# A change to a kernel

A Trainium2 kernel in raw Bass. Each change is traced through the code before it is run; then its result is given, and at the end why.

## The inputs

From the reference program:

~~~python
kernel_name = 'mk_prb_d1_jaxref_r8_ecc7ff'
_drawn_inputs = setup_inputs
def setup_inputs(seed: int=0):
    np.random.seed(seed)
    _w = jnp.asarray
    def _L0_attn_setup():
        import jax, jax.numpy as jnp
        import numpy as np
        D_MODEL = 256
        N_HEADS = 16
        N_KV = 4
        GROUP = N_HEADS // N_KV
        D_K = D_MODEL // N_HEADS
        D_V = D_MODEL // N_KV
        THETA = 10000.0
        Q_DIM = N_HEADS * D_K
        K_DIM = N_KV * D_K
        V_DIM = N_KV * D_V
        def _apply_rope(t, sin, cos):
            half = t.shape[-1] // 2
            x1, x2 = (t[..., :half], t[..., half:])
            rot = jnp.concatenate([-x2, x1], axis=-1)
            return t * cos + rot * sin
        key = jax.random.key(seed)
        k1, k2, k3 = jax.random.split(key, 3)
        x = jax.random.normal(k1, (2, 256, D_MODEL), dtype=jnp.float32)
        W_attn = jax.random.normal(k2, (D_MODEL, Q_DIM + K_DIM + V_DIM), dtype=jnp.float32) * 0.02
        W_out = jax.random.normal(k3, (N_HEADS * D_V, D_MODEL), dtype=jnp.float32) * 0.02
        b_out = jnp.zeros((D_MODEL,), dtype=jnp.float32)
        return {'x': x, 'W_attn': W_attn, 'W_out': W_out, 'b_out': b_out}
    _L0_attn_in = _L0_attn_setup()
    def _L0_ffn_setup():
        import jax, jax.numpy as jnp
        import numpy as np
        H, I, E, K = (256, 512, 8, 2)
        B, S = (1, 256)
        def _silu_mul(gu):
            d = gu.shape[-1] // 2
            return jax.nn.silu(gu[..., :d]) * gu[..., d:]
        key = jax.random.key(seed)
        ks = jax.random.split(key, 6)
        w_scale = 0.02
        return {'x': jax.random.normal(ks[0], (B, S, H), jnp.float32), 'gate_w': jax.random.normal(ks[1], (H, E), jnp.float32) * w_scale, 'base_gate_up': jax.random.normal(ks[2], (H, 2 * I), jnp.float32) * w_scale, 'base_down': jax.random.normal(ks[3], (I, H), jnp.float32) * w_scale, 'expert_gate_up': jax.random.normal(ks[4], (E, H, 2 * I), jnp.float32) * w_scale, 'expert_down': jax.random.normal(ks[5], (E, I, H), jnp.float32) * w_scale}
    _L0_ffn_in = _L0_ffn_setup()
    _d = {'L0_attn_x': _L0_attn_in['x'], 'L0_attn_W_attn': _L0_attn_in['W_attn'], 'L0_attn_W_out': _L0_attn_in['W_out'], 'L0_attn_b_out': _L0_attn_in['b_out'], 'L0_ffn_gate_w': _L0_ffn_in['gate_w'], 'L0_ffn_base_gate_up': _L0_ffn_in['base_gate_up'], 'L0_ffn_base_down': _L0_ffn_in['base_down'], 'L0_ffn_expert_gate_up': _L0_ffn_in['expert_gate_up'], 'L0_ffn_expert_down': _L0_ffn_in['expert_down']}
    _x0 = _d['L0_attn_x']
    _d['L0_attn_x'] = jax.random.normal(jax.random.fold_in(jax.random.key(seed), 1), (2, 1024, 256), dtype=_x0.dtype)
    del _x0
    return _d
def setup_inputs(seed=0):
    import zlib
    import numpy as np
    out = dict(_drawn_inputs(seed))
    spreads = {'L0_attn_b_out': (0.0, 0.789)}
    factors = {'L0_attn_W_attn': 8.0,
     'L0_attn_W_out': 8.0,
     'L0_ffn_gate_w': 3.873,
     'L0_ffn_expert_gate_up': 3.336,
     'L0_ffn_expert_down': 3.34,
     'L0_ffn_base_gate_up': 8.0,
     'L0_ffn_base_down': 8.0}
    for name, (base, spread) in spreads.items():
        noise = np.random.default_rng([zlib.crc32(name.encode()), seed]).standard_normal(out[name].shape)
        drawn = base * np.exp(spread * noise) if base else spread * noise
        out[name] = jnp.asarray(drawn.astype(out[name].dtype))
    for name, factor in factors.items():
        out[name] = (out[name] * factor).astype(out[name].dtype)
    return out
~~~

## The kernel

This version passes the check below. Parts that the changes do not touch are left out, as marked.

~~~python
from contextlib import ExitStack
import concourse.bass as bass
import concourse.mybir as mybir
P = 128
B, L, D = 2, 1024, 256
NH, NKV, DK, DV = 16, 4, 16, 64
E, I = 8, 512
TOK = B * L
NT = TOK // P
TB = L // P
KC = D // P
IC = I // P
NHK = NH + NKV
QK_COLS = NHK * DK
VG_COLS = NKV * DV + E
# ... lines 16 to 22 stand in the diff
GROUPS = B * NKV
QH = 512
QT = QH // P
UNITS = GROUPS * 2 * (L // QH)
EPS = 1e-5
SCALE = DK ** -0.5
C_ID, C_TRI, C_COS, C_SIN = 0, 128, 256, 384
# ... lines 30 to 33 left out
def build(nc, x, w_attn, w_out, b_out, gate_w, base_gu, base_dn, exp_gu, exp_dn, consts, out):
    F32, F32R, I32 = mybir.dt.float32, mybir.dt.float32r, mybir.dt.int32
    ALU, ACT, AX = mybir.AluOpType, mybir.ActivationFunctionType, mybir.AxisListType
    ds = bass.ds
    ctx = ExitStack()
# ... lines 39 to 44 stand in the diff
        yd = nc.dram_tensor("yd", (ROWS, D), F32, kind="Internal").ap()
        qd = nc.dram_tensor("qd", ((GROUPS + 1) * 2 * L, P), F32, kind="Internal").ap()
        kd = nc.dram_tensor("kd", ((GROUPS // 2 + 1) * L, 2 * ST), F32, kind="Internal").ap()
        vd = nc.dram_tensor("vd", ((GROUPS // 2 + 1) * L, 2 * DV), F32, kind="Internal").ap()
        cd = nc.dram_tensor("cd", ((UNITS + 1) * P, QH), F32, kind="Internal").ap()
        cst = sb("cst", [P, C_ALL])
        zero = sb("zero", [P, D])
        ones = sb("ones", [P, P])
        bias = sb("bias", [P, D])
        ident = cst[:, C_ID:C_ID + P]
        tri = cst[:, C_TRI:C_TRI + P]
# ... lines 56 to 66 stand in the diff
        ctx_nrm = big[:, 13312:14336].rearrange("p (r q) -> p r q", r=2)
        den = big[:, 14336:14848]
        rden = big[:, 14848:15360]
        y_pick = big[:, 15360:15360 + NT * 2 * D].rearrange("p (t s d) -> p t s d", t=NT, s=2)
        ct = big[:, 23552:27648].rearrange("p (r c q) -> p r c q", r=4, c=8)
        mid = sb("mid", [P, 4608])
        xs = mid[:, 0:NT * D].rearrange("p (t d) -> p t d", d=D)
# ... lines 74 to 84 stand in the diff
        rope_b = wrk[:, 3712:4352].rearrange("p (r h c) -> p r h c", r=2, h=NHK)
        roped = wrk[:, 4352:4992].rearrange("p (r h c) -> p r h c", r=2, h=NHK)
# ... lines 87 to 93 stand in the diff
        fy = wrk[:, 2560:2560 + 2 * D].rearrange("p (r d) -> p r d", r=2)
        fa = wrk[:, 3072:3072 + 2 * D].rearrange("p (r d) -> p r d", r=2)
        fb = wrk[:, 3584:3584 + 2 * D].rearrange("p (r d) -> p r d", r=2)
        xt_in = sb("xt_in", [P, 2, D])
        xT = sb("xT", [P, 2, D])
# ... lines 99 to 106 left out
        r_eq = sb("r_eq", [P, NT * E * E])
# ... lines 108 to 111 left out
        wts = sb("wts", [P, 4, NT])
        cum = sb("cum", [P, 2, 8 + NT, E])
        cumt = sb("cumt", [P, 2, 4 + E])
        ntl = sb("ntl", [P, E])
        slotf = sb("slotf", [P, NT, E])
# ... lines 117 to 128 stand in the diff
        s_bn, s_mv, s_veps, s_std, s_rstd = sem("bn_done"), sem("mv_done"), sem("veps_done"), sem("std_done"), sem("rstd_done")
        a_xn = sem("a_xn_ready")
        a_xl = sem("a_xn_tile")
        a_xtp, a_xt = sem("a_xT_in_psum"), sem("a_xT_ready")
        a_qk, a_vg = sem("a_qk_in_psum"), sem("a_vg_in_psum")
        a_vev = sem("a_v_evacuated")
        a_ra, a_rb = sem("a_rope_cos"), sem("a_rope_sin")
        a_ro, a_hi, a_lo = sem("a_roped"), sem("a_high_part"), sem("a_low_part")
        a_qst = [sem(f"a_qkv_stored{i}") for i in range(2)]
        r_ch, r_sel, r_cnt, r_d, r_e, r_pos = sem("r_chain"), sem("r_selected"), sem("r_counted"), sem("r_diff"), sem("r_exp"), sem("r_pos_ready")
        s_disp = sem("rows_dispatched")
        f_xl = [sem(f"f_x_loaded{i}") for i in range(2)]
        f_xtp, f_xt = sem("f_xT_in_psum"), sem("f_xT_ready")
        f_g, f_u, f_th, f_s, f_h = sem("f_gate_in_psum"), sem("f_up_in_psum"), sem("f_tanh"), sem("f_gate_silu"), sem("f_hidden")
        f_htp, f_ht, f_y, f_ye = sem("f_hT_in_psum"), sem("f_hT_ready"), sem("f_y_in_psum"), sem("f_y_evacuated")
        f_ys = [sem(f"f_y_stored{i}") for i in range(2)]
        t_q = [sem(f"t_q_loaded{i}") for i in range(4)]
        t_k, t_v = sem("t_k_loaded"), [sem(f"t_v_loaded{i}") for i in range(2)]
# ... lines 147 to 179 left out
        FILL_AGO = [3, 2, 4, 3, 3, 2, 4, 3]
        def misc_of(lu, slot):
            return [n for l, n in BODY if l == lu and SLOT[n] == slot]
# ... lines 183 to 195 stand in the diff
            sp.dma_start(cst[:, :], consts).then_inc(s_cst, 16)
            xv = x.rearrange("b (t p) d -> p (b t) d", p=P)
            for j in range(4):
                sp.dma_start(xs[:, 4 * j:4 * j + 4, :], xv[:, 4 * j:4 * j + 4, :]).then_inc(s_x[j], 16)
            sp.dma_start(w_in[:, :, 0:QK_COLS + NKV * DV], w_attn.rearrange("(k p) n -> p k n", p=P)).then_inc(s_win, 16)
            sp.dma_start(w_in[:, :, QK_COLS + NKV * DV:], gate_w.rearrange("(k p) n -> p k n", p=P)).then_inc(s_win, 16)
            sp.dma_start(bias[:, :], b_out.partition_broadcast(P)).then_inc(s_bias, 16)
            for b in range(B):
# ... lines 204 to 206 left out
                with sp.Fori(0, TB // 2) as i:
                    for h in range(2):
# ... lines 209 to 211 left out
                        sp.dma_start(vb[ds(row, P), :, :], v_out[:, h, :].rearrange("p (c d) -> p c d", c=NKV // 2)).then_inc(a_qst[h], 16)
# ... lines 213 to 278 left out
            for t in range(NT):
                b, tb = divmod(t, TB)
                half, q0 = divmod(tb, QT)
# ... lines 282 to 291 left out
                sp.dma_start(ct[:, t % 4, :, :], src[half, :, :, q0 * P:(q0 + 1) * P]).then_inc(o_ct[t % 4], 16)
# ... lines 293 to 297 left out
        def _(pool):
            nc.gpsimd.memset(zero[:, :], 0.0).then_inc(s_mem, 1)
            nc.gpsimd.memset(ones[:, :], 1.0).then_inc(s_mem, 1)
            nc.gpsimd.memset(stack[:, :, :, MCOL:], 0.0).then_inc(s_mem, 1)
            pool.wait_ge(s_mem, 3)
# ... lines 303 to 309 stand in the diff
                nc.gpsimd.tensor_scalar(xt_in[:, t, :], xs[:, t, :], 1.0, 0.0, ALU.mult, ALU.add).then_inc(a_xl, 1)
            for b in range(B):
                with pool.Fori(0, TB // 2 - b) as i:
                    for h in range(2):
# ... lines 314 to 316 left out
                        nc.gpsimd.tensor_tensor(xt_in[:, h:h + 1, :], xs[:, ds(t + 2, 1), :], zero[:, :].unsqueeze(1), ALU.add).then_inc(a_xl, 1)
                        pool.wait_ge(a_hi, 2 * t + 2)
                        nc.gpsimd.tensor_tensor(stack[:, h, 0:NH, 2 * DK:3 * DK].bitcast(F32R), roped[:, h, 0:NH, :],
                                                stack[:, h, 0:NH, 0:DK], ALU.subtract).then_inc(a_lo, 1)
                        nc.gpsimd.tensor_tensor(stack[:, h, NH:, DK:2 * DK].bitcast(F32R), roped[:, h, NH:, :],
                                                stack[:, h, NH:, 0:DK], ALU.subtract).then_inc(a_lo, 1)
            for t in (NT - 2, NT - 1):
                h = t % 2
                pool.wait_ge(a_hi, 2 * t + 2)
                nc.gpsimd.tensor_tensor(stack[:, h, 0:NH, 2 * DK:3 * DK].bitcast(F32R), roped[:, h, 0:NH, :],
                                        stack[:, h, 0:NH, 0:DK], ALU.subtract).then_inc(a_lo, 1)
                nc.gpsimd.tensor_tensor(stack[:, h, NH:, DK:2 * DK].bitcast(F32R), roped[:, h, NH:, :],
                                        stack[:, h, NH:, 0:DK], ALU.subtract).then_inc(a_lo, 1)
# ... lines 330 to 341 stand in the diff
            nc.gpsimd.memset(k_nat[:, :, 2 * ST:], 0.0).then_inc(t_kpad, 1)
            nc.gpsimd.memset(v_nat[:, 1, :, :], 0.0).then_inc(t_set, 1)
            pool.wait_ge(f_y, NF)
            nc.gpsimd.memset(acc[:, 1, :, :, :], 1.0).then_inc(t_set, 1)
            pool.sem_inc(t_add, 6)
            with pool.Fori(0, UNITS // 8) as it:
                for lu in range(8):
                    u2 = lu % 2
                    for a, (first, kt) in enumerate([(0, 1), (2, 3), (None, 4), (None, 5), (None, 6), (None, 7)]):
                        pool.wait_ge(t_e, at(it, lu, 8, kt + 3))
                        o = acc[:, u2, a % 2, :, :]
                        if first is None:
                            pool.wait_ge(t_add, at(it, lu, 6, 6 + a - 1))
                            nc.gpsimd.tensor_tensor(o, o, probs[:, kt, :, :], ALU.add).then_inc(t_add, 1)
                        else:
# ... lines 357 to 361 left out
                            nc.gpsimd.tensor_tensor(o, probs[:, first, :, :], probs[:, kt, :, :], ALU.add).then_inc(t_add, 1)
            for h in range(2):
                pool.wait_ge(f_ys[h], YS_ALL[h])
            for t in range(NT):
                for s in range(2):
                    pool.indirect_dma_start(y_pick[:, t, s, :], None, yd,
                                            bass.IndirectOffsetOnAxis(ap=pos[:, s, t:t + 1], axis=0)).then_inc(o_y[t % 4], 16)
                if t >= 3:
# ... lines 370 to 381 stand in the diff
                act.sem_inc(t_cst[h], 16)
                act.sem_inc(o_st[h], 16)
            act.sem_inc(t_e, 2)
            act.sem_inc(t_pv, 5)
            act.sem_inc(t_nrm, 2)
            def std_of(q):
                act.wait_ge(s_veps, q + 1)
# ... lines 389 to 397 stand in the diff
            def a_xT_out(t, h):
                act.wait_ge(a_xtp, t + 1)
                act.wait_ge(a_vg, t + 1)
                nc.scalar.activation(xT[:, h, :], bank[5 * h][:, 0:D], ACT.Copy).then_inc(a_xt, 1)
            def a_out(t, h, stored):
# ... lines 403 to 405 left out
                nc.scalar.activation(lg[:, ds(t, 1), :], bank[3 + h][:, NKV * DV:VG_COLS].unsqueeze(1), ACT.Copy).then_inc(a_vev, 1)
                act.wait_ge(a_ro, t + 3)
                nc.scalar.activation(stack[:, h, 0:NH, 0:2 * DK].rearrange("p h (c k) -> p h c k", c=2).bitcast(F32R),
                                     roped[:, h, 0:NH, :].unsqueeze(2).to_broadcast([P, NH, 2, DK]), ACT.Copy).then_inc(a_hi, 1)
                nc.scalar.activation(stack[:, h, NH:, 0:4 * DK].rearrange("p h (c k) -> p h c k", c=2)[:, :, :, 0:DK].bitcast(F32R),
                                     roped[:, h, NH:, :].unsqueeze(2).to_broadcast([P, NKV, 2, DK]), ACT.Copy).then_inc(a_hi, 1)
            a_xT_out(0, 0)
            for q in range(4):
                if q in (1, 2):
                    std_of(q + 1)
                with act.Fori(0, 2 - q // 3) as i:
                    for h in range(2):
# ... lines 418 to 423 stand in the diff
            act.dma_start(qd[GROUPS * 2 * L:, :].rearrange("(k p) d -> p k d", p=P),
                          zero[:, 0:P].unsqueeze(1).to_broadcast([P, 2 * L // P, P])).then_inc(s_zero, 16)
            act.dma_start(kd[GROUPS // 2 * L:, :].rearrange("(k p) d -> p k d", p=P),
                          zero[:, 0:2 * ST].unsqueeze(1).to_broadcast([P, L // P, 2 * ST])).then_inc(s_zero, 16)
            act.dma_start(vd[GROUPS // 2 * L:, :].rearrange("(k p) d -> p k d", p=P),
# ... lines 429 to 441 stand in the diff
            tanh(0, 0)
            ev_xT(1, 1)
            def act_step(n, h):
                tanh(n, h)
                ev_hT(n - 1, 1 - h)
                act.wait_ge(f_u, n)
                ev_xT(n + 1, 1 - h)
            for n in range(1, 5):
                act_step(n, n % 2)
                if n == 3:
                    act.wait_ge(r_d, 1)
                    nc.scalar.activation(wts[:, 1, :], wts[:, 0, :], ACT.Exp).then_inc(r_e, 1)
# ... lines 454 to 465 stand in the diff
            def ev_misc(it, lu, name):
                act.wait_ge(t_misc, misc_index(it, lu, name) + 1)
                if name == "T1":
                    dst = QT1[:, (lu + 3) % 2, :]
# ... lines 470 to 478 left out
                nc.scalar.activation(dst, ps_misc, ACT.Copy).then_inc(t_miscev, 1)
            ADDS = [1, 1, 2, 2, 3, 4, 5, 6]
            def act_gap(n, gap):
                item, _ = gaps.get((n, gap), ((0, 0), None))
                if isinstance(item[1], str):
# ... lines 484 to 497 stand in the diff
                    for m in range(4):
                        for name in misc_of(lu, 2 * m):
                            ev_misc(it, lu, name)
# ... lines 501 to 506 left out
                        if m == 0:
                            act.wait_ge(t_pv, at(it, lu, 8, 8))
                            act.wait_ge(t_nrm, at(it, lu, 1, 1))
                            nc.scalar.activation(ctx_raw[:, (lu + 1) % 2, :], ps_ctx, ACT.Copy).then_inc(t_cev, 1)
# ... lines 511 to 525 left out
        def _(dve):
            def layer_norm(q):
                tiles = range(4 * q, 4 * q + 4)
# ... lines 529 to 545 left out
            dve.wait_ge(s_cst, 16)
            for q in range(4):
                if q in (1, 2):
                    layer_norm(q + 1)
                with dve.Fori(0, 2) as i:
                    for h in range(2):
# ... lines 552 to 557 left out
                        sn = sinT[:, ds(tb, 1), :].to_broadcast([P, NHK, DK])
                        nc.vector.tensor_tensor(rope_a[:, h, :, :], qk, cs, ALU.mult).then_inc(a_ra, 1)
                        nc.vector.tensor_tensor(rope_b[:, h, :, 0:H2], qk[:, :, H2:], sn[:, :, 0:H2], ALU.mult).then_inc(a_rb, 1)
                        nc.vector.tensor_tensor(rope_b[:, h, :, H2:], qk[:, :, 0:H2], sn[:, :, H2:], ALU.mult).then_inc(a_rb, 1)
                        dve.wait_ge(a_ra, t + 1)
# ... lines 563 to 568 stand in the diff
            def gate_up(n, h):
# ... lines 570 to 578 stand in the diff
            steps = [0]
            def link(ins):
                steps[0] += 1
                ins.then_inc(r_ch, 1)
                dve.wait_ge(r_ch, steps[0])
            dve.wait_ge(a_vev, NT)
            dve.wait_ge(s_mem, 7)
# ... lines 586 to 589 left out
            c_end, x_end = 0, 1
# ... lines 591 to 621 left out
            def route_tiles():
# ... lines 623 to 629 left out
                for sh in (1, 2, 4):
                    link(V.tensor_tensor(cumt[:, 1 - s2, 4:], cumt[:, s2, 4:], cumt[:, s2, 4 - sh:4 + E - sh], ALU.add))
                    s2 = 1 - s2
            def route_experts():
                cm2 = r_eq[:, 0:XTILES * E].rearrange("p (k e) -> p k e", e=E)
# ... lines 635 to 641 stand in the diff
                link(V.tensor_tensor(slotf[:, :, :], cum[:, c_end, 8:, :], tmp[:, :, :], ALU.subtract))
                link(V.tensor_tensor(slotf[:, :, :], slotf[:, :, :], pre, ALU.add))
                link(V.tensor_tensor(slotf[:, :, :], slotf[:, :, :], ntl[:, :].unsqueeze(1).to_broadcast([P, NT, E]), ALU.add))
            def route_positions():
                for s in range(2):
                    link(V.tensor_tensor(tmp[:, :, :], sel[:, s, :, :], slotf[:, :, :], ALU.mult))
                    link(V.tensor_reduce(posf[:, s, :], tmp[:, :, :], AX.X, ALU.add))
# ... lines 649 to 656 stand in the diff
                part()
            n0 = len(between)
# ... lines 659 to 665 stand in the diff
                dve.wait_ge(t_p1, at(it, lu + 2, 16, j + 1))
                V.tensor_reduce(mpart[:, lu % 2, j:j + 1], ps_misc if it is None else bank[FILL_BANK[j % 8]], AX.X, ALU.max).then_inc(t_red, 1)
            def negmax(it, lu):
# ... lines 669 to 676 left out
            def normalise(it, lu):
                dve.wait_ge(t_rd, at(it, lu, 4, 4))
                dve.wait_ge(t_cev, at(it, lu, 1, 1))
                dve.wait_ge(t_cst[(lu + 1) % 2], 16 * (lu // 2) + 16 if it is None else it * 64 + (16 * (lu // 2) + 16))
                V.tensor_tensor(ctx_nrm[:, (lu + 1) % 2, :], ctx_raw[:, (lu + 1) % 2, :], rden, ALU.mult).then_inc(t_nrm, 1)
            def total(it, lu):
                dve.wait_ge(t_add, at(it, lu, 6, 6))
                a = acc[:, (lu - 1) % 2, :, :, :]
                V.tensor_tensor(a[:, 0, :, :], a[:, 0, :, :], a[:, 1, :, :], ALU.add).then_inc(t_sum, 1)
            def dve_gap(n, gap):
                item, _ = gaps.get((n, gap), ((0, ""), None))
                if not isinstance(item[1], str):
                    reduce(None, *item)
# ... lines 690 to 705 stand in the diff
            with dve.Fori(0, UNITS // 8) as it:
                for lu in range(8):
                    for m in range(4):
# ... lines 709 to 742 left out
        def _(pe):
            mm = nc.tensor.matmul
            tr = nc.tensor.transpose
            pe.wait_ge(s_cst, 16)
            pe.wait_ge(s_win, 32)
            def a_xT_in(t, h):
                pe.wait_ge(a_xl, t + 1)
                for k in range(KC):
                    last = tr(bank[5 * h][:, k * P:(k + 1) * P], xt_in[:, h, k * P:(k + 1) * P], ident)
                last.then_inc(a_xtp, 1)
            def a_project(t, h):
                pe.wait_ge(a_xt, t + 1)
                pe.wait_ge(a_ro, t + 1)
                for k in range(KC):
                    last = mm(bank[1 + h][:, 0:QK_COLS], xT[:, h, k * P:(k + 1) * P], w_in[:, k, 0:QK_COLS],
                              start=k == 0, stop=k == KC - 1)
                last.then_inc(a_qk, 1)
                for k in range(KC):
                    last = mm(bank[3 + h][:, 0:VG_COLS], xT[:, h, k * P:(k + 1) * P], w_in[:, k, QK_COLS:],
                              start=k == 0, stop=k == KC - 1)
                last.then_inc(a_vg, 1)
# ... lines 764 to 774 left out
            pe.wait_ge(a_vev, NT)
            def x_T(n, h, l):
                if l is None:
# ... lines 778 to 791 stand in the diff
                for k in range(IC):
                    last = tr(bank[5][:, k * P:(k + 1) * P], hid[:, h, k * P:(k + 1) * P], ident)
# ... lines 794 to 838 stand in the diff
                    pe.wait_ge(t_red, at(it, lu + 2, 16, 4 * ((SLOT[name] + 1) // 2) - 1))
                if name == "T1":
                    v = lu + 3
                    cnt = v // 4 * 16 + 16 if it is None else it * 32 + (v // 4 * 16 + 16)
                    pe.wait_ge(t_q[v % 4], cnt)
                    for j in range(QT):
                        last = tr(ps_misc[:, j * P:(j + 1) * P], q_nat[:, v % 4, j, :], ident)
                elif name == "T2":
                    v = lu + 1
                    pe.wait_ge(t_negm, at(it, v, 1, 1))
                    for j in range(QT):
                        last = tr(ps_misc[:, j * P:(j + 1) * P], q_nat[:, v % 4, j, :], ident)
                elif name == "DEN":
                    pe.wait_ge(t_sum, at(it, lu, 1, 1))
                    for e in range(2):
                        last = mm(ps_misc[e * DV:(e + 1) * DV, :], ones[:, 0:DV], acc[:, (lu - 1) % 2, 0, e, :],
                                  start=True, stop=True)
                else:
# ... lines 857 to 861 left out
                    for j in range(QT):
                        last = tr(ps_misc[:, j * P:(j + 1) * P], k_nat[:, (k % 2) * QT + j, c0:c0 + P], ident)
# ... lines 864 to 875 left out
            def scores(it, lu, kt):
# ... lines 877 to 880 left out
                for e in range(2):
                    last = mm(ps_s[kt % 2][:, e * 512:(e + 1) * 512], KT[:, g2, e, kt * P:(kt + 1) * P], QT2[:, lu % 2, :],
                              start=True, stop=True)
                last.then_inc(t_s, 1)
            def weighted(it, lu, kt, start, stop):
                g2 = lu // 4 % 2
                for e in range(2):
                    last = mm(ps_ctx[e * DV:(e + 1) * DV, :], v_nat[:, g2, kt, :], probs[:, kt, e, :], start=start, stop=stop)
                last.then_inc(t_pv, 1)
            def pe_gap(n, gap):
                item, before = gaps.get((n, gap), (None, None))
                if item is None:
                    return
                if before is not None and not isinstance(before[1], str):
                    pe.wait_ge(t_red, at(None, before[0] + 2, 16, before[1] + 1))
                elif before is not None:
                    pe.wait_ge(t_miscev, misc_index(None, *before) + 1)
                if isinstance(item[1], str):
                    misc(None, *item)
                else:
                    fill(None, *item)
# ... lines 902 to 922 stand in the diff
            pe.wait_ge(f_ye, NF)
            pe.wait_ge(t_set, 4)
# ... lines 925 to 956 left out
            for e in range(2):
                last = mm(ps_misc[e * DV:(e + 1) * DV, :], ones[:, 0:DV], acc[:, 1, 0, e, :], start=True, stop=True)
            last.then_inc(t_misc, 1)
            pe.wait_ge(o_w, 16)
            for t in range(NT):
# ... lines 962 to 965 left out
                for c in range(PAIRS):
                    last = mm(bank[h][:, 0:D], ct[:, t % 4, c, :], wo[:, c, :], start=c == 0, stop=c == PAIRS - 1)
                last.then_inc(o_mm, 1)
    return nc
def make_consts():
# ... lines 971 to 977 left out
    def tiles(a):
# ... lines 979 to 996 left out
        args.append(nc.dram_tensor(name, a.shape, mybir.dt.from_np(a.dtype), kind="ExternalInput").ap())
# ... lines 998 to 1003 left out
~~~

## The check

Each version is built for the chip and then run in the instruction-level simulator with its race detector on. The run must end, and the outputs must be finite and agree with the reference within bounds. A version can fail by a data race, a semaphore race, a deadlock, NaN or inf, wrong values, a read of memory that it has not written, or a refusal by the build. The simulator fills memory that was never written with NaN and refuses most reads of bytes that still belong to an earlier tile.

## Change 1, to the kernel above

~~~diff
--- before.py
+++ after.py
@@ -16,7 +16,8 @@
 XTILES = 2 * NT + E - 1
 NF = NT + XTILES
 ROWS = NF * P
-TAIL = 12
+RING = 4
+TAIL = 16
 ST = 64
 MCOL = 48
 PAIRS = NH // 2
@@ -39,6 +40,10 @@
     with ctx:
         def sb(name, shape, dt=F32):
             return ctx.enter_context(nc.sbuf_tensor(name, shape, dt))
+        def sb_both(name, shape):
+            with nc.sbuf_tensor(name + "_r", shape, F32R) as as_r:
+                pass
+            return sb(name, shape), as_r
         def sem(name):
             return ctx.enter_context(nc.semaphore(name))
         xd = nc.dram_tensor("xd", (ROWS, D), F32, kind="Internal").ap()
@@ -56,11 +61,9 @@
         cosT = cst[:, C_COS:C_COS + TB * DK].rearrange("p (t d) -> p t d", d=DK)
         sinT = cst[:, C_SIN:C_SIN + TB * DK].rearrange("p (t d) -> p t d", d=DK)
         tie = cst[:, C_TIE:C_TIE + E * E].rearrange("p (e f) -> p e f", f=E)
-        big = sb("big", [P, (E + 1) * (KC * 2 * I + IC * D)])
-        n_gu = (E + 1) * KC * 2 * I
-        w_gu = big[:, 0:n_gu]
-        w_dn = big[:, n_gu:n_gu + (E + 1) * IC * D]
         GU, DN = KC * 2 * I, IC * D
+        WS = GU + DN
+        big, ring = sb_both("big", [P, RING * 2 * WS + WS])
         probs = big[:, 0:8 * 2 * QH].rearrange("p (k h q) -> p k h q", k=8, h=2)
         acc = big[:, 8192:12288].rearrange("p (u a h q) -> p u a h q", u=2, a=2, h=2)
         ctx_raw = big[:, 12288:13312].rearrange("p (r q) -> p r q", r=2)
@@ -74,11 +77,19 @@
         q_nat = mid[:, 0:4 * QT * P].rearrange("p (r t c) -> p r t c", r=4, t=QT)
         k_nat = mid[:, 2048:2048 + TB * 3 * ST].rearrange("p (t c) -> p t c", t=TB)
         v_nat = mid[:, 3584:3584 + 2 * TB * DV].rearrange("p (r t d) -> p r t d", r=2, t=TB)
-        KT = sb("KT", [P, 2, 2, L], F32R)
-        QT1 = sb("QT1", [P, 2, QH], F32R)
-        QT2 = sb("QT2", [P, 2, QH], F32R)
-        w_in = sb("w_in", [P, KC, QK_COLS + VG_COLS])
-        wrk = sb("wrk", [P, 2 * (NHK * ST + NKV * DV + 3 * QK_COLS)])
+        KT_raw, KT = sb_both("KT", [P, 2, 2, L])
+        QT_raw, QTs = sb_both("QT", [P, 4, QH])
+        QT1 = QTs[:, 0:2, :]
+        QT2 = QTs[:, 2:4, :]
+        base_gu_w = KT[:, :, :, :].rearrange("p a b c -> p (a b c)")
+        base_dn_w = QTs[:, :, :].rearrange("p a c -> p (a c)")
+        base_gu_raw = KT_raw[:, :, :, :].rearrange("p a b c -> p (a b c)")
+        base_dn_raw = QT_raw[:, :, :].rearrange("p a c -> p (a c)")
+        w_in, w_in_r = sb_both("w_in", [P, KC, QK_COLS + VG_COLS])
+        hidT_lo = w_in_r[:, :, :].rearrange("p k n -> p (k n)")[:, 0:2 * I].rearrange("p (r c) -> p r c", r=2)
+        xT_hi = sb("xT_hi", [P, 2, D], F32R)
+        xT_lo = sb("xT_lo", [P, 2, D], F32R)
+        wrk, wrk_r = sb_both("wrk", [P, 2 * (NHK * ST + NKV * DV + 3 * QK_COLS)])
         stack = wrk[:, 0:2560].rearrange("p (r h c) -> p r h c", r=2, h=NHK)
         v_out = wrk[:, 2560:3072].rearrange("p (r c) -> p r c", r=2)
         rope_a = wrk[:, 3072:3712].rearrange("p (r h c) -> p r h c", r=2, h=NHK)
@@ -87,7 +98,7 @@
         gate_t = wrk[:, 0:1024].rearrange("p (r c) -> p r c", r=2)
         gate_s = wrk[:, 1024:2048].rearrange("p (r c) -> p r c", r=2)
         hid = wrk[:, 2048:3072].rearrange("p (r c) -> p r c", r=2)
-        hidT = wrk[:, 3072:4096].rearrange("p (r c) -> p r c", r=2)
+        hidT_hi = wrk_r[:, 3072:4096].rearrange("p (r c) -> p r c", r=2)
         y_sb = wrk[:, 4096:4608].rearrange("p (r c) -> p r c", r=2)
         wo = wrk[:, 0:8 * D].rearrange("p (c d) -> p c d", c=8)
         fx = wrk[:, 2048:2048 + 2 * D].rearrange("p (r d) -> p r d", r=2)
@@ -117,12 +128,18 @@
         posf = sb("posf", [P, 2, NT])
         pos = sb("pos", [P, 2, NT], I32)
         etf = sb("etf", [P, XTILES])
-        etab = sb("etab", [P, 2 + XTILES], I32)
+        nought = sb("nought", [P, 1])
+        eslot = sb("eslot", [P, XTILES], I32)
+        eready = sb("eready", [P, XTILES], I32)
+        efree = sb("efree", [P, E - RING], I32)
         ps_s = [ctx.enter_context(nc.psum_tensor(f"ps_s{i}", [P, 2 * 512], F32)) for i in range(2)]
         ps = [ctx.enter_context(nc.psum_tensor(f"ps{i}", [P, 512], F32)) for i in range(4, 8)]
         bank = [ps_s[0][:, 0:512], ps_s[0][:, 512:1024], ps_s[1][:, 0:512], ps_s[1][:, 512:1024]] + [p[:, :] for p in ps]
         ps_ctx, ps_misc = bank[6], bank[7]
-        s_cst, s_win, s_wbase, s_wexp, s_bias = sem("cst_in"), sem("w_in_in"), sem("w_base_in"), sem("w_experts_in"), sem("bias_in")
+        s_cst, s_win, s_wbase, s_bias = sem("cst_in"), sem("w_in_in"), sem("w_base_in"), sem("bias_in")
+        s_wexp = [sem(f"w_expert_in{i}") for i in range(2)]
+        w_free, w_hi, w_split, b_hi, b_split = sem("w_place_free"), sem("w_high_parts"), sem("w_expert_split"), sem("w_base_high"), sem("w_base_split")
+        r_tab, f_xtl, f_htl = sem("r_tables_ready"), sem("f_xT_low_ready"), sem("f_hT_low_ready")
         s_x = [sem(f"x_in{i}") for i in range(4)]
         s_mem = sem("constants_set")
         s_zero = sem("scratch_zeroed")
@@ -183,13 +200,18 @@
         def at(it, lu, per, plus=0):
             return per * lu + plus if it is None else it * (8 * per) + (per * lu + plus)
         YS_ALL = [16 + 16 * ((NF + 1 - h) // 2) for h in range(2)]
+        def base_part(q):
+            third = slice(q * DN, (q + 1) * DN) if q < 2 else slice(0, DN)
+            low = slice(third.start + (GU if q < 2 else DN), third.stop + (GU if q < 2 else DN))
+            raw, w = (base_gu_raw, base_gu_w) if q < 2 else (base_dn_raw, base_dn_w)
+            return raw[:, low], w[:, third], w[:, low]
         fills = [[(lu, j) for j in range(16)] for lu in (-2, -1)]
         items = PRO[:6] + fills[0] + PRO[6:] + fills[1]
         gaps = {}
         g = 0
         for k, item in enumerate(items):
-            gaps[divmod(4 * (NF - TAIL) + g, 4)] = (item, items[k - 1] if k else None)
-            g += 1 if k >= 6 else 2
+            gaps[divmod(3 * (NF - TAIL) + g, 3)] = (item, items[k - 1] if k else None)
+            g += 1
         block = ctx.enter_context(nc.Block())
         @block.sync
         def _(sp):
@@ -303,7 +325,7 @@
             nc.gpsimd.memset(stack[:, :, NH:, MCOL:MCOL + 1], 1.0).then_inc(s_mem, 1)
             nc.gpsimd.memset(cum[:, :, :, :], 0.0).then_inc(s_mem, 1)
             nc.gpsimd.memset(cumt[:, :, :], 0.0).then_inc(s_mem, 1)
-            nc.gpsimd.memset(etab[:, 0:2], E).then_inc(s_mem, 1)
+            nc.gpsimd.memset(nought[:, :], 0.0).then_inc(s_mem, 1)
             pool.wait_ge(s_mem, 7)
             pool.wait_ge(a_xn, 2)
             for t in range(2):
@@ -330,12 +352,33 @@
             for t in range(2):
                 pool.wait_ge(a_xtp, NT - 1 + t)
                 nc.gpsimd.tensor_scalar(xt_in[:, t, :], xs[:, t, :], 1.0, 0.0, ALU.mult, ALU.add).then_inc(a_xl, 1)
+            def split(e):
+                o = e % RING * 2 * WS
+                hi, lo, raw = ring[:, o:o + WS], ring[:, o + WS:o + 2 * WS], big[:, o + WS:o + 2 * WS]
+                pool.wait_ge(s_wexp[e // RING], 32 * (e % RING + 1))
+                nc.gpsimd.tensor_scalar(hi, raw, 1.0, 0.0, ALU.mult, ALU.add).then_inc(w_hi, 1)
+                pool.wait_ge(w_hi, e + 1)
+                nc.gpsimd.tensor_tensor(lo, raw, hi.bitcast(F32), ALU.subtract).then_inc(w_split, 1)
+            for e in range(RING):
+                split(e)
             pool.wait_ge(s_zero, 16 * 7)
             pool.wait_ge(r_pos, 2)
             for t in range(NT):
                 for s in range(2):
                     pool.indirect_dma_start(xd, bass.IndirectOffsetOnAxis(ap=pos[:, s, t:t + 1], axis=0),
                                             xs[:, t, :], None).then_inc(s_disp, 16)
+            pool.wait_ge(r_tab, 3)
+            for e in range(RING, E):
+                tiles = pool.value_load(efree[0:1, e - RING:e - RING + 1], min_val=NT, max_val=NF)
+                pool.wait_ge(f_y, tiles)
+                nc.gpsimd.tensor_tensor(nought[:, :], nought[:, :], nought[:, :], ALU.add).then_inc(w_free, 1)
+                pool.wait_ge(w_free, e - RING + 1)
+                o = e % RING * 2 * WS + WS
+                pool.dma_start(big[:, o:o + GU].rearrange("p (k n) -> p k n", k=KC),
+                               exp_gu[e].rearrange("(k p) n -> p k n", p=P)).then_inc(s_wexp[1], 16)
+                pool.dma_start(big[:, o + GU:o + WS].rearrange("p (k n) -> p k n", k=IC),
+                               exp_dn[e].rearrange("(k p) n -> p k n", p=P)).then_inc(s_wexp[1], 16)
+                split(e)
             pool.wait_ge(s_disp, 16 * 2 * NT)
             pool.wait_ge(f_xtp, NT)
             nc.gpsimd.memset(k_nat[:, :, 0:ST], 0.0).then_inc(t_kpad, 1)
@@ -370,12 +413,12 @@
                     pool.wait_ge(o_y[(t - 3) % 4], 32 * ((t - 3) // 4 + 1))
         @block.scalar
         def _(act):
-            def load_gu(e):
-                act.dma_start(w_gu[:, ds(e * GU, GU)].rearrange("p (k n) -> p k n", k=KC),
-                              exp_gu[ds(e, 1), :, :].rearrange("e (k p) n -> p (e k) n", p=P)).then_inc(s_wexp, 16)
-            def load_dn(e):
-                act.dma_start(w_dn[:, ds(e * DN, DN)].rearrange("p (k n) -> p k n", k=IC),
-                              exp_dn[ds(e, 1), :, :].rearrange("e (k p) n -> p (e k) n", p=P)).then_inc(s_wexp, 16)
+            def load_expert(e):
+                o = e * 2 * WS + WS
+                act.dma_start(big[:, o:o + GU].rearrange("p (k n) -> p k n", k=KC),
+                              exp_gu[e].rearrange("(k p) n -> p k n", p=P)).then_inc(s_wexp[0], 16)
+                act.dma_start(big[:, o + GU:o + WS].rearrange("p (k n) -> p k n", k=IC),
+                              exp_dn[e].rearrange("(k p) n -> p k n", p=P)).then_inc(s_wexp[0], 16)
             for h in range(2):
                 act.sem_inc(a_qst[h], 16)
                 act.sem_inc(f_ys[h], 16)
@@ -389,9 +432,9 @@
                 nc.scalar.activation(std[:, 4 * q:4 * q + 4], veps[:, 4 * q:4 * q + 4], ACT.Sqrt).then_inc(s_std, 1)
             std_of(0)
             std_of(1)
-            act.dma_start(w_gu[:, E * GU:].rearrange("p (k n) -> p k n", k=KC),
+            act.dma_start(base_gu_raw[:, GU:].rearrange("p (k n) -> p k n", k=KC),
                           base_gu.rearrange("(k p) n -> p k n", p=P)).then_inc(s_wbase, 16)
-            act.dma_start(w_dn[:, E * DN:].rearrange("p (k n) -> p k n", k=IC),
+            act.dma_start(base_dn_raw[:, DN:].rearrange("p (k n) -> p k n", k=IC),
                           base_dn.rearrange("(k p) n -> p k n", p=P)).then_inc(s_wbase, 16)
             act.sem_inc(a_vg, 2)
             act.sem_inc(a_ro, 2)
@@ -418,6 +461,12 @@
                         t = i * 2 + (4 * q + h)
                         a_xT_out(t + 1, 1 - h)
                         a_out(t, h, i * 48 + (16 + 96 * q))
+                if q < 3:
+                    raw, hi, _ = base_part(q)
+                    act.wait_ge(s_wbase, 32)
+                    nc.scalar.activation(hi, raw, ACT.Copy).then_inc(b_hi, 1)
+                if q in (1, 2):
+                    load_expert(q - 1)
             a_xT_out(NT - 1, 1)
             a_out(NT - 2, 0, 16 + 48 * (NT // 2 - 1))
             a_out(NT - 1, 1, 16 + 48 * (NT // 2 - 1))
@@ -429,13 +478,13 @@
                           zero[:, 0:2 * DV].unsqueeze(1).to_broadcast([P, L // P, 2 * DV])).then_inc(s_zero, 16)
             def ev_xT(n, h):
                 act.wait_ge(f_xtp, n + 1)
-                nc.scalar.activation(xT[:, h, :], bank[0][:, 0:D], ACT.Copy).then_inc(f_xt, 1)
+                nc.scalar.activation(xT_hi[:, h, :], bank[0][:, 0:D], ACT.Copy).then_inc(f_xt, 1)
             def tanh(n, h):
                 act.wait_ge(f_g, n + 1)
                 nc.scalar.activation(gate_t[:, h, :], bank[1 + 2 * h], ACT.Tanh, scale=0.5).then_inc(f_th, 1)
             def ev_hT(n, h):
                 act.wait_ge(f_htp, n + 1)
-                nc.scalar.activation(hidT[:, h, :], bank[5], ACT.Copy).then_inc(f_ht, 1)
+                nc.scalar.activation(hidT_hi[:, h, :], bank[5], ACT.Copy).then_inc(f_ht, 1)
             ev_xT(0, 0)
             for h in range(2):
                 act.wait_ge(a_qst[h], 16 + 48 * (NT // 2))
@@ -454,12 +503,9 @@
                 k0, k1 = XTILES * (n - 1) // 4, XTILES * n // 4
                 act.dma_start(xd[TOK + k0 * P:TOK + k1 * P, :].rearrange("(k p) d -> p k d", p=P),
                               zero[:, :].unsqueeze(1).to_broadcast([P, k1 - k0, D])).then_inc(s_zero, 16)
-            with act.Fori(0, E // 2) as i:
-                for h in range(2):
-                    load_gu(i * 2 + h)
-                    load_dn(i * 2 + h)
-                    act_step(i * 2 + (5 + h), 1 - h)
-            n0 = 5 + E
+                if n > 2:
+                    load_expert(n - 1)
+            n0 = 5
             with act.Fori(0, (NF - TAIL - n0) // 2) as i:
                 for h in range(2):
                     act_step(i * 2 + (n0 + h), 1 - h)
@@ -484,14 +530,13 @@
                     ev_misc(None, *item)
             for n in range(NF - TAIL, NF):
                 tanh(n, n % 2)
+                ev_hT(n - 1, 1 - n % 2)
                 act_gap(n, 0)
-                ev_hT(n - 1, 1 - n % 2)
                 act_gap(n, 1)
-                act_gap(n, 2)
                 if n + 1 < NF:
                     act.wait_ge(f_u, n)
                     ev_xT(n + 1, 1 - n % 2)
-                act_gap(n, 3)
+                act_gap(n, 2)
             ev_hT(NF - 1, (NF - 1) % 2)
             with act.Fori(0, UNITS // 8) as it:
                 for lu in range(8):
@@ -563,6 +608,10 @@
                         dve.wait_ge(a_rb, 2 * t + 2)
                         dve.wait_ge(a_qst[h], i * 48 + (16 + 96 * q))
                         nc.vector.tensor_tensor(roped[:, h, :, :], rope_a[:, h, :, :], rope_b[:, h, :, :], ALU.add).then_inc(a_ro, 1)
+                if q < 3:
+                    raw, hi, lo = base_part(q)
+                    dve.wait_ge(b_hi, q + 1)
+                    nc.vector.tensor_tensor(lo, raw, hi.bitcast(F32), ALU.subtract).then_inc(b_split, 1)
             def gate_silu(n, h):
                 dve.wait_ge(f_th, n + 1)
                 V.scalar_tensor_tensor(gate_s[:, h, :], gate_t[:, h, :], 1.0, bank[1 + 2 * h], ALU.add, ALU.mult).then_inc(f_s, 1)
@@ -570,9 +619,12 @@
                 dve.wait_ge(f_s, n + 1)
                 dve.wait_ge(f_u, n + 1)
                 V.scalar_tensor_tensor(hid[:, h, :], gate_s[:, h, :], 0.5, bank[2 + 2 * h], ALU.mult, ALU.mult).then_inc(f_h, 1)
-            def gate(n, h):
-                gate_silu(n, h)
-                gate_up(n, h)
+            def low_xT(n, h):
+                dve.wait_ge(f_xt, n + 1)
+                V.tensor_tensor(xT_lo[:, h, :], bank[0][:, 0:D], xT_hi[:, h, :].bitcast(F32), ALU.subtract).then_inc(f_xtl, 1)
+            def low_hT(n, h):
+                dve.wait_ge(f_ht, n + 1)
+                V.tensor_tensor(hidT_lo[:, h, :], bank[5], hidT_hi[:, h, :].bitcast(F32), ALU.subtract).then_inc(f_htl, 1)
             def ev_y(n, h):
                 dve.wait_ge(f_y, n + 1)
                 V.tensor_copy(y_sb[:, h, :], bank[6][:, 0:D]).then_inc(f_ye, 1)
@@ -635,7 +687,12 @@
                 link(V.tensor_tensor(cm2, cumt[:, x_end, 4:].unsqueeze(1).to_broadcast([P, XTILES, E]),
                                      cst[:, C_TIX:C_TIX + XTILES].unsqueeze(2).to_broadcast([P, XTILES, E]), ALU.is_le))
                 link(V.tensor_reduce(etf[:, :], cm2, AX.X, ALU.add))
-                link(V.tensor_scalar(etab[:, 2:], etf[:, :], float(E - 1), None, ALU.min))
+                link(V.tensor_scalar(etf[:, :], etf[:, :], float(E - 1), None, ALU.min))
+                eq = r_eq[:, 0:XTILES]
+                link(V.tensor_scalar(eq, etf[:, :], float(RING), -float(RING), ALU.is_ge, ALU.mult))
+                V.tensor_tensor(eslot[:, :], etf[:, :], eq, ALU.add).then_inc(r_tab, 1)
+                V.tensor_scalar(eready[:, :], etf[:, :], 1.0, None, ALU.add).then_inc(r_tab, 1)
+                V.tensor_scalar(efree[:, :], cumt[:, x_end, 4:4 + E - RING], float(NT), None, ALU.add).then_inc(r_tab, 1)
             def route_slots():
                 link(V.tensor_tensor(ntl[:, :], cumt[:, x_end, 4:], ntl[:, :], ALU.subtract))
                 link(V.tensor_scalar(ntl[:, :], ntl[:, :], float(P), float(TOK), ALU.mult, ALU.add))
@@ -649,8 +706,13 @@
                     V.tensor_copy(pos[:, s, :], posf[:, s, :]).then_inc(r_pos, 1)
             between = [route_rank, route_rank2, route_select, route_counts, route_tiles, route_slots, route_positions,
                        route_experts, route_weights]
+            low_xT(0, 0)
             for n, part in enumerate(between):
-                gate(n, n % 2)
+                gate_silu(n, n % 2)
+                if n:
+                    low_hT(n - 1, (n - 1) % 2)
+                gate_up(n, n % 2)
+                low_xT(n + 1, (n + 1) % 2)
                 if n:
                     dve.wait_ge(f_ys[(n - 1) % 2], (n - 1) // 2 * 16 + 16)
                     ev_y(n - 1, (n - 1) % 2)
@@ -659,7 +721,10 @@
             with dve.Fori(0, (NF - TAIL - n0) // 2) as i:
                 for h in range(2):
                     n = i * 2 + (n0 + h)
-                    gate(n, (n0 + h) % 2)
+                    gate_silu(n, (n0 + h) % 2)
+                    low_hT(n - 1, (n0 + h - 1) % 2)
+                    gate_up(n, (n0 + h) % 2)
+                    low_xT(n + 1, (n0 + h - 1) % 2)
                     dve.wait_ge(f_ys[(n0 + h - 1) % 2], i * 16 + ((n0 + h - 1) // 2 * 16 + 16))
                     ev_y(n - 1, (n0 + h - 1) % 2)
             def reduce(it, lu, j):
@@ -690,16 +755,20 @@
                     if item[1] == 15:
                         negmax(None, item[0])
             for n in range(NF - TAIL, NF):
+                gate_silu(n, n % 2)
+                low_hT(n - 1, (n - 1) % 2)
                 dve_gap(n, 0)
-                gate_silu(n, n % 2)
+                gate_up(n, n % 2)
                 dve_gap(n, 1)
-                gate_up(n, n % 2)
-                dve_gap(n, 2)
+                if n + 1 < NF:
+                    low_xT(n + 1, (n + 1) % 2)
                 dve.wait_ge(f_ys[(n - 1) % 2], (n - 1) // 2 * 16 + 16)
                 ev_y(n - 1, (n - 1) % 2)
-                dve_gap(n, 3)
+                dve_gap(n, 2)
+            low_hT(NF - 1, (NF - 1) % 2)
             dve.wait_ge(f_ys[(NF - 1) % 2], (NF - 1) // 2 * 16 + 16)
             ev_y(NF - 1, (NF - 1) % 2)
+            dve.wait_ge(w_split, E)
             V.memset(probs[:, 6, :, :], 1.0).then_inc(t_set, 1)
             V.memset(probs[:, 7, :, :], 1.0).then_inc(t_set, 1)
             dve.wait_ge(t_set, 4)
@@ -778,14 +847,26 @@
                     pe.wait_ge(a_xl, NT + n + 1)
                 else:
                     pe.wait_ge(f_xl[h], l)
-                pe.wait_ge(f_xt, n)
+                if not (isinstance(n, int) and n == 0):
+                    pe.wait_ge(f_xt, n)
+                    pe.wait_ge(f_xtl, n)
                 for k in range(KC):
                     last = tr(bank[0][:, k * P:(k + 1) * P], xt_in[:, h, k * P:(k + 1) * P], ident)
                 last.then_inc(f_xtp, 1)
+            BASE = None
             def up(n, h, half, e):
+                pe.wait_ge(f_xt, n + 1)
+                pe.wait_ge(f_xtl, n + 1)
                 for k in range(KC):
-                    last = mm(bank[1 + 2 * h + half], xT[:, h, k * P:(k + 1) * P],
-                              w_gu[:, ds(e * GU + (k * 2 * I + half * I), I)], start=k == 0, stop=k == KC - 1)
+                    o = k * 2 * I + half * I
+                    if e is BASE:
+                        hi, lo = base_gu_w[:, o:o + I], base_gu_w[:, GU + o:GU + o + I]
+                    else:
+                        hi, lo = ring[:, ds(e * (2 * WS) + o, I)], ring[:, ds(e * (2 * WS) + (WS + o), I)]
+                    x_hi, x_lo = xT_hi[:, h, k * P:(k + 1) * P], xT_lo[:, h, k * P:(k + 1) * P]
+                    for j, (a, b) in enumerate([(x_hi, hi), (x_hi, lo), (x_lo, hi)]):
+                        last = mm(bank[1 + 2 * h + half], a, b,
+                                  start=k == 0 and j == 0, stop=k == KC - 1 and j == 2)
                 last.then_inc((f_g, f_u)[half], 1)
             def h_T(n, h):
                 pe.wait_ge(f_h, n + 1)
@@ -794,45 +875,59 @@
                 last.then_inc(f_htp, 1)
             def down(n, h, e):
                 pe.wait_ge(f_ht, n + 1)
+                pe.wait_ge(f_htl, n + 1)
                 for k in range(IC):
-                    last = mm(bank[6][:, 0:D], hidT[:, h, k * P:(k + 1) * P], w_dn[:, ds(e * DN + k * D, D)],
-                              start=k == 0, stop=k == IC - 1)
+                    o = k * D
+                    if e is BASE:
+                        hi, lo = base_dn_w[:, o:o + D], base_dn_w[:, DN + o:DN + o + D]
+                    else:
+                        hi, lo = ring[:, ds(e * (2 * WS) + (GU + o), D)], ring[:, ds(e * (2 * WS) + (WS + GU + o), D)]
+                    h_hi, h_lo = hidT_hi[:, h, k * P:(k + 1) * P], hidT_lo[:, h, k * P:(k + 1) * P]
+                    for j, (a, b) in enumerate([(h_hi, hi), (h_hi, lo), (h_lo, hi)]):
+                        last = mm(bank[6][:, 0:D], a, b,
+                                  start=k == 0 and j == 0, stop=k == IC - 1 and j == 2)
                 last.then_inc(f_y, 1)
             def step(n, h, xl, e, e_before):
-                pe.wait_ge(f_xt, n + 1)
                 up(n, h, 0, e)
                 h_T(n - 1, 1 - h)
                 up(n, h, 1, e)
                 x_T(n + 1, 1 - h, xl)
-                pe.wait_ge(f_ye, n - 1) if not isinstance(n, int) or n > 1 else None
+                if not (isinstance(n, int) and n == 1):
+                    pe.wait_ge(f_ye, n - 1)
                 down(n - 1, 1 - h, e_before)
-            pe.wait_ge(a_xl, NT + 1)
-            for k in range(KC):
-                last = tr(bank[0][:, k * P:(k + 1) * P], xt_in[:, 0, k * P:(k + 1) * P], ident)
-            last.then_inc(f_xtp, 1)
-            pe.wait_ge(f_xt, 1)
-            pe.wait_ge(s_wbase, 32)
-            up(0, 0, 0, E)
-            up(0, 0, 1, E)
+            x_T(0, 0, None)
+            pe.wait_ge(b_split, 3)
+            up(0, 0, 0, BASE)
+            up(0, 0, 1, BASE)
             x_T(1, 1, None)
             for n in range(1, 4):
-                step(n, n % 2, 16 * ((n + 1) // 2), E, E)
+                step(n, n % 2, 16 * ((n + 1) // 2), BASE, BASE)
             pe.wait_ge(r_sel, 1)
             pe.wait_ge(s_mem, 2)
             sflat = sel[:, 2, :, :].rearrange("p t e -> p (t e)")
             mm(bank[7][:, 0:NT * E], tri, sflat, start=True, stop=True)
             mm(bank[7][:, NT * E:2 * NT * E], ones[:, :], sflat, start=True, stop=True).then_inc(r_cnt, 1)
-            step(4, 0, 32, E, E)
+            step(4, 0, 32, BASE, BASE)
             with pe.Fori(0, (NT - 6) // 2) as i:
                 for h in range(2):
-                    step(i * 2 + (5 + h), 1 - h, i * 16 + 48, E, E)
-            pe.wait_ge(s_wexp, 16 * 2 * E)
-            pe.wait_ge(r_pos, 2)
-            with pe.Fori(0, (NF - TAIL - NT + 1) // 2) as i:
+                    step(i * 2 + (5 + h), 1 - h, i * 16 + 48, BASE, BASE)
+            step(NT - 1, 1, 16 * (NT // 2), BASE, BASE)
+            pe.wait_ge(r_tab, 3)
+            def slot_of(k):
+                return pe.value_load(eslot[0:1, k:k + 1] if isinstance(k, int) else eslot[0:1, ds(k, 1)],
+                                     min_val=0, max_val=RING - 1)
+            def experts_by(k):
+                return pe.value_load(eready[0:1, k:k + 1] if isinstance(k, int) else eready[0:1, ds(k, 1)],
+                                     min_val=1, max_val=E)
+            e1, split_by = slot_of(0), experts_by(0)
+            pe.wait_ge(w_split, split_by)
+            step(NT, 0, 16 * (NT // 2), e1, BASE)
+            with pe.Fori(0, (NF - TAIL - NT - 1) // 2) as i:
                 for h in range(2):
-                    e0 = pe.value_load(etab[0:1, ds(i * 2 + h, 1)], min_val=0, max_val=E)
-                    e1 = pe.value_load(etab[0:1, ds(i * 2 + (h + 1), 1)], min_val=0, max_val=E)
-                    step(i * 2 + (NT - 1 + h), 1 - h, i * 16 + 16 * (NT // 2), e1, e0)
+                    k = i * 2 + (1 + h)
+                    e0, e1, split_by = slot_of(i * 2 + h), slot_of(k), experts_by(k)
+                    pe.wait_ge(w_split, split_by)
+                    step(i * 2 + (NT + 1 + h), 1 - h, i * 16 + 16 * (NT // 2 + h), e1, e0)
             def misc(it, lu, name):
                 pe.wait_ge(t_miscev, misc_index(it, lu, name)) if not (it is None and (lu, name) == PRO[0]) else None
                 if it is not None:
@@ -902,21 +997,19 @@
             pe.wait_ge(t_kpad, 2)
             for n in range(NF - TAIL, NF):
                 h = n % 2
-                e0 = pe.value_load(etab[0:1, n - NT + 1:n - NT + 2], min_val=0, max_val=E)
-                e1 = pe.value_load(etab[0:1, n - NT + 2:n - NT + 3], min_val=0, max_val=E)
-                pe.wait_ge(f_xt, n + 1)
+                k = n - NT
+                e0, e1, split_by = slot_of(k - 1), slot_of(k), experts_by(k)
+                pe.wait_ge(w_split, split_by)
                 up(n, h, 0, e1)
+                h_T(n - 1, 1 - h)
                 pe_gap(n, 0)
-                h_T(n - 1, 1 - h)
+                up(n, h, 1, e1)
                 pe_gap(n, 1)
-                up(n, h, 1, e1)
-                pe_gap(n, 2)
                 if n + 1 < NF:
                     x_T(n + 1, 1 - h, 16 * ((n + 1) // 2))
                 pe.wait_ge(f_ye, n - 1)
                 down(n - 1, 1 - h, e0)
-                pe_gap(n, 3)
-            pe.wait_ge(f_ht, NF - 1)
+                pe_gap(n, 2)
             h_T(NF - 1, (NF - 1) % 2)
             pe.wait_ge(f_ye, NF - 1)
             down(NF - 1, (NF - 1) % 2, e1)
~~~

### Trace

1. Hunks in order.
 - Constants: `RING = 4`, `TAIL` 12 to 16.
 - `sb_both` gives F32R and F32 names to the same bytes.
 - `big` becomes `ring`/`big`. KT and QT also hold the base weights. `xT_hi`, `xT_lo`, `hidT_lo` (over `w_in`) and `hidT_hi` (over `wrk`) are new.
 - New tables `eslot`, `eready`, `efree`, and semaphores `s_wexp[2]`, `w_free`, `w_hi`, `w_split`, `b_hi`, `b_split`, `r_tab`, `f_xtl`, `f_htl`.
 - `gaps` has three per step.
 - Pool: `split(e)` and loads for experts 4..7.
 - ACT: `load_expert`, base high parts, high copies.
 - DVE: base low parts, `low_xT`, `low_hT`, tables, tail order.
 - PE: three-term matmuls, new loop bounds, slot loads, tail order.

2. Sizes. GU = 2*2*512 = 2048, DN = 4*256 = 1024, WS = 3072. The new `big` is 4*6144+3072 = 27648 words, and the old one was 9*3072 = 27648. KT stays at 4096 words and QT at 2048. Growth is about 4 KiB for `xT_hi` and `xT_lo`. A full total cannot be formed from the printed lines. `ct` ends at 27648, which fits.

3. Base weights. Raw lands in KT words 2048..4095 and QT words 1024..2047. `base_part(0)` takes high 0:1024 and low 2048:3072. Part 1 takes 1024:2048 and 3072:4096. Part 2 takes QT 0:1024 and 1024:2048. ACT waits `s_wbase` 32 (both DMAs in full), DVE waits `b_hi` q+1, and PE waits `b_split` 3. Every half is written before `up(0, 0, 0, BASE)`. The last base use is down(15) in step 16, long before the tail at n = 39 refills KT. Closed.

4. Does bank 0 stay safe with two readers? ACT copies it and DVE waits `f_xt` n+1 before subtracting, so the two reads are ordered. PE waits `f_xt` n and `f_xtl` n before the next transposes. For bank 5, `down(n-1)` waits `f_ht` n and `f_htl` n, and h_T(n) follows it on PE. The removed `pe.wait_ge(f_ht, NF - 1)` is covered by down(NF-2) in the last tail trip. `xT_hi[1-h]` is rewritten after `f_u` n, when up(n-1) is done. `xT_lo` follows through `f_xt`. `hidT_hi` and `hidT_lo` are rewritten only after h_T(n), which PE runs after down(n-2). Closed.

5. Can a step deadlock? At n = 5, PE does up-0, then h_T(4), whose `f_h` 5 comes from the previous DVE trip. ACT does tanh(5), then ev_hT(4). DVE does gate_silu(5), then low_hT(4), then waits `f_u` 6. PE gives that, then x_T(6). ACT evacuates it after `f_u` 5, DVE subtracts, PE's down(4) runs, and DVE's ev_y(4) follows. No cycle. In the tail the gap positions agree on all three engines: after h_T and its evacuation, after the up half, and after down. The old layout held 48 gap positions with 2 for each of the first six items, so there are at most 42 items. The new 48 positions hold them.

6. Ring freeing. `efree` is NT plus the inclusive tile end of expert e-4. The last tile of that expert is n = 16+end-1, so `f_y` = 16+end is exactly its down. PE's first tile of expert 4 waits `w_split` 5. Pool needs only `f_y` 16+cum[0], which is reached earlier. PE also waits `t_kpad` 2 before the tail, which sits behind split(7). That needs `f_y` >= 16+cum[3], while PE has reached down(37), giving 38. So cum[3] must be at most 22. With 4096 assignments spread nearly evenly, four experts take about 16 to 20 tiles. No hang is expected.

7. Tables. The slot is e-4 when e >= 4, and ready is e+1 in 1..8. `r_tab` 3 precedes the loads. `eq` reuses `r_eq` after the linked reduce. Closed.

8. Expert loads 0..3. ACT issues eight DMAs on `s_wexp[0]`, two per expert, with no wait on it between experts. Pool waits `32 * (e % RING + 1)`. Can `s_wexp[0]` >= 32 be met by parts of expert 1's DMAs while expert 0's are unfinished? The Trainium skill's DMA page, on why a DMA increments by 16, states exactly this: a later DMA's early engine completions fill the count. Load 1 is issued after phase q = 2 and load 0 after q = 1, with nothing ordering completion. This is a hazard, possible rather than certain to be reported, since load 0 is probably long finished. Experts 4..7 are clean: each pair is awaited in full before the next is issued.

9. PE loop bounds. NF = 16+39 = 55, so NF-TAIL = 39. The second loop has (39-16-1)//2 = 11 trips, n = 17..38. Steps before it: 0..4, then 5..14 in (16-6)//2 = 5 trips of two, then 15, then 16. All n are covered once.

10. The load counts for x tiles. `x_T(m, parity, l)` waits `pe.wait_ge(f_xl[h], l)`. From the unrolled lines, `16 * ((n + 1) // 2)` gives tile m = n+1 the value 16*(m//2): tile 2 has 16, tile 3 has 16, tile 4 has 32. Step 4 passes 32 for tile 5. The base loop passes i*16+48 for tiles 6 and 7, and its last trip (i = 4) passes 112 for tiles 14 and 15. Step 15 passes 128 for tile 16, which is right. Step 16 passes 128 for tile 17, which is right.

11. Expert loop, `step(i * 2 + (NT + 1 + h), 1 - h, i * 16 + 16 * (NT // 2 + h), e1, e0)`. With i = 0, h = 0, n = 17 and the next tile is 18 in buffer 0. The needed count is 16*9 = 144, and the line passes 16*8 = 128. With h = 1, n = 18, tile 19 in buffer 1 needs 144 and gets 144. Middle trip i = 5, h = 0: n = 27, tile 28 needs 224 and gets 208. Last trip i = 10, h = 0: n = 37, tile 38 needs 304 and gets 288. Every even tile from 18 to 38 waits one load short.

12. Could another wait close this? PE before the transposes waits `f_xt` n and `f_xtl` n, which concern evacuation of tile 17 from bank 0. `w_split`, `f_h` and `f_ye` say nothing of the DMA into `xt_in[:, 0, :]`. The value 128 on `f_xl[0]` was already met for tile 16. The SP load lines are left out, but the per-tile count is fixed by the waits of the unrolled steps and of the tail (tile 40 waits 320). So x_T(18) may read `xt_in[:, 0, :]` while its DMA is writing, or before. The skill's DMA page says that only the full completion increment shows the data landed. Nothing orders the two accesses.

13. Ranking. The short wait in step 11 is present on every schedule and in eleven tiles: an unordered DMA write and PE read of `xt_in`. The shared count in step 8 comes earlier in time, but depends on how overlapping completions are treated. The forecast is a data race on `xt_in`, with a semaphore race on `s_wexp[0]` as second choice.

Verdict before the run: it fails with a data race (chance of passing: 6 in 100).

### Result

The version failed with a semaphore race.

~~~text
SemaphoreRace: Pool (I-756) waits for semaphore $104 w_expert_in0 >= 32, which can be met by Activation (I-1524) (incremented it to 16), Activation (I-1525) (incremented it to 32) and also by Activation (I-1585) (incremented it to 48), Activation (I-1586) (incremented it to 64): on hardware the wait may pass after either.
~~~

## Trying a fix

Step 8 found the reported fault: Pool I-756 waits for `w_expert_in0` >= 32, while Activation I-1585 and I-1586 can supply parts of that count before I-1524 and I-1525 finish. Experts 0 to 3 need separate semaphores. The short `f_xl` wait of step 11 is mended too.

~~~diff
--- before.py
+++ after.py
@@ -138,5 +138,5 @@
         ps_ctx, ps_misc = bank[6], bank[7]
         s_cst, s_win, s_wbase, s_bias = sem("cst_in"), sem("w_in_in"), sem("w_base_in"), sem("bias_in")
-        s_wexp = [sem(f"w_expert_in{i}") for i in range(2)]
+        s_wexp = [sem(f"w_expert_in{i}") for i in range(RING + 1)]
         w_free, w_hi, w_split, b_hi, b_split = sem("w_place_free"), sem("w_high_parts"), sem("w_expert_split"), sem("w_base_high"), sem("w_base_split")
         r_tab, f_xtl, f_htl = sem("r_tables_ready"), sem("f_xT_low_ready"), sem("f_hT_low_ready")
@@ -356,5 +356,5 @@
                 o = e % RING * 2 * WS
                 hi, lo, raw = ring[:, o:o + WS], ring[:, o + WS:o + 2 * WS], big[:, o + WS:o + 2 * WS]
-                pool.wait_ge(s_wexp[e // RING], 32 * (e % RING + 1))
+                pool.wait_ge(s_wexp[min(e, RING)], 32 * (max(e - RING, 0) + 1))
                 nc.gpsimd.tensor_scalar(hi, raw, 1.0, 0.0, ALU.mult, ALU.add).then_inc(w_hi, 1)
                 pool.wait_ge(w_hi, e + 1)
@@ -376,7 +376,7 @@
                 o = e % RING * 2 * WS + WS
                 pool.dma_start(big[:, o:o + GU].rearrange("p (k n) -> p k n", k=KC),
-                               exp_gu[e].rearrange("(k p) n -> p k n", p=P)).then_inc(s_wexp[1], 16)
+                               exp_gu[e].rearrange("(k p) n -> p k n", p=P)).then_inc(s_wexp[RING], 16)
                 pool.dma_start(big[:, o + GU:o + WS].rearrange("p (k n) -> p k n", k=IC),
-                               exp_dn[e].rearrange("(k p) n -> p k n", p=P)).then_inc(s_wexp[1], 16)
+                               exp_dn[e].rearrange("(k p) n -> p k n", p=P)).then_inc(s_wexp[RING], 16)
                 split(e)
             pool.wait_ge(s_disp, 16 * 2 * NT)
@@ -417,7 +417,7 @@
                 o = e * 2 * WS + WS
                 act.dma_start(big[:, o:o + GU].rearrange("p (k n) -> p k n", k=KC),
-                              exp_gu[e].rearrange("(k p) n -> p k n", p=P)).then_inc(s_wexp[0], 16)
+                              exp_gu[e].rearrange("(k p) n -> p k n", p=P)).then_inc(s_wexp[e], 16)
                 act.dma_start(big[:, o + GU:o + WS].rearrange("p (k n) -> p k n", k=IC),
-                              exp_dn[e].rearrange("(k p) n -> p k n", p=P)).then_inc(s_wexp[0], 16)
+                              exp_dn[e].rearrange("(k p) n -> p k n", p=P)).then_inc(s_wexp[e], 16)
             for h in range(2):
                 act.sem_inc(a_qst[h], 16)
@@ -928,5 +928,5 @@
                     e0, e1, split_by = slot_of(i * 2 + h), slot_of(k), experts_by(k)
                     pe.wait_ge(w_split, split_by)
-                    step(i * 2 + (NT + 1 + h), 1 - h, i * 16 + 16 * (NT // 2 + h), e1, e0)
+                    step(i * 2 + (NT + 1 + h), 1 - h, i * 16 + 16 * (NT // 2 + 1), e1, e0)
             def misc(it, lu, name):
                 pe.wait_ge(t_miscev, misc_index(it, lu, name)) if not (it is None and (lu, name) == PRO[0]) else None
~~~

Each of experts 0 to 3 has one semaphore whose only two DMAs make up the 32 awaited. Experts 4 to 7 keep a shared one, but each pair is issued after the previous pair was awaited. Tiles 18 and 19 now both wait for 144, and later pairs rise by 16. Three more semaphores are needed, likely within the limit. The chief risk is a second fault in omitted lines or in the new ring and tail ordering. Chance of passing: 77 in 100.

The patched version passed the check.

The passing run confirms that the patch clears the reported race; it was not run on a chip. The patch cures the fault by counting: all eight early DMAs stay issued where the change put them. Separate semaphores are one cure, not the only one: issuing each expert's loads only after the wait for the expert before it would remove this race too. The mended `f_xl` wait only restores the count that the even tiles 18 to 38 need. No run tested that hunk alone, and the SP lines that load `xt_in` are left out, so what the short wait would report is not shown.

## Why change 1 failed

The rule that decides the case comes from the Trainium skill's DMA page: where nothing orders the DMAs in flight on a semaphore one after another, only the full count of all of them shows landed data. The page reports stale partitions observed on trn2, so on a chip `split(0)` could read unfinished raw weights. The earlier kernel shared one semaphore too, but was protected by waiting for the grand total, `pe.wait_ge(s_wexp, 16 * 2 * E)`.

The trace in hindsight. Step 8 quoted the right wait and the right rule, then discounted it: "possible rather than certain to be reported, since load 0 is probably long finished". The message objects to what the wait can be met by, whatever the likely timing. Step 13 had placed this hazard earlier in time, yet ranked it second. Pool meets `split(0)` before `xd` is even dispatched, while the short wait of step 11 first matters at n = 17.

Step 11's arithmetic holds: tile 18 needs 144 and `i * 16 + 16 * (NT // 2 + h)` gives 128 at h = 0. The patched version has `16 * (NT // 2 + 1)`, which gives 144 for both values of h at i = 0.

To carry over. When a change replaces one wait for the total of all DMAs on a semaphore by waits for partial counts, check that every later DMA on that semaphore is ordered after the earlier wait, or after the completion of the DMAs which that wait counts. If one is ordered after neither, it is a semaphore race whatever the likely timing.
